# A change to a kernel

A Trainium2 kernel in Tile for eight cores. Each change is traced through the code before it is run; then its result is given, and at the end why.

## The inputs

From the reference program:

~~~python
kernel_name = 'mk_macaron_d1_jaxref_r8_aba1bb'
~~~

The reference program's inputs, by name, type and shape, before any split over the cores:

~~~text
L0_attn_x: bfloat16 [16, 256, 128]
L0_attn_w_q: bfloat16 [16, 128, 64]
L0_attn_w_k: bfloat16 [16, 128, 64]
L0_attn_w_v: bfloat16 [16, 128, 64]
L0_attn_w_o: bfloat16 [1024, 128]
L0_ffn_gate_weight: bfloat16 [8, 128]
L0_ffn_ln_gamma: bfloat16 [128]
L0_ffn_ln_beta: bfloat16 [128]
L0_ffn_wi: bfloat16 [8, 128, 512]
L0_ffn_wo: bfloat16 [8, 512, 128]
L0_ffn_conf_w1: bfloat16 [64, 128]
L0_ffn_conf_b1: bfloat16 [64]
L0_ffn_conf_w2: bfloat16 [1, 64]
L0_ffn_conf_b2: bfloat16 [1]
L0_ffn_comp_w: bfloat16 [1, 128]
L0_ffn_comp_b: bfloat16 [1]
~~~

## The kernel

This version passes the check below.

~~~python
import concourse.bass as bass
import concourse.tile as tile
from concourse import mybir
from concourse.libnrt import get_dma_mask_from_physical, logical_to_physical_core_id
from concourse.masks import make_identity
F32 = mybir.dt.float32
BF = mybir.dt.bfloat16
F16 = mybir.dt.float16
ALU = mybir.AluOpType
ACTF = mybir.ActivationFunctionType
AX = mybir.AxisListType
EPS = 1e-5
NE = 8
CAP = 256
NSLOT = 1024
LIM = 128
BIG = 16384.0
RLO, RHI = 1e-30, 1e30
I32 = mybir.dt.int32
ALL = [list(range(8))]
def input_shard_spec():
    return {"L0_attn_x": (("core_a", "core_b", "hbm"), None, None)}
def kernel(tc, ins, outs):
    nc = tc.nc
    ins = {k: v[tuple(slice(None) for _ in v.shape)] for k, v in ins.items()}
    outs = [o[tuple(slice(None) for _ in o.shape)] for o in outs]
    V, S, T, G = nc.vector, nc.scalar, nc.tensor, nc.gpsimd
    with (
        tc.sbuf_pool(name="cst", bufs=1) as cst,
        tc.sbuf_pool(name="wk", bufs=1) as wk,
        tc.sbuf_pool(name="rot", bufs=2) as rot,
        tc.psum_pool(name="pa", bufs=1) as pa,
        tc.psum_pool(name="pb", bufs=1) as pb,
        tc.manual_schedule(engines={mybir.EngineType.PE, mybir.EngineType.Activation, mybir.EngineType.DVE}),
    ):
        def psA(k, dtype=F32, w=1024):
            return pa.tile([128, w], dtype, name=f"psA{k}", tag=f"psA{k}", offset=4096 * k)
        def psE(k):
            return pa.tile([128, 512], F32, name=f"psE{k}", tag=f"psE{k}", offset=2048 * k)
        def psB(k, dtype=F32, w=512):
            return pb.tile([128, w], dtype, name=f"psB{k}", tag=f"psB{k}")
        X = wk.tile([128, 4, 128], BF, name="X")
        gw = cst.tile([10, 128], BF, name="gw")
        nc.sync.dma_start(out=X[:].rearrange("p (b r) h -> p b r h", b=2),
                          in_=ins["L0_attn_x"].rearrange("b (p r) h -> p b r h", r=2))
        nc.scalar.dma_start(out=gw[0:8, :], in_=ins["L0_ffn_gate_weight"])
        nc.scalar.dma_start(out=gw[8:9, :], in_=ins["L0_ffn_ln_gamma"].rearrange("(o h) -> o h", o=1))
        nc.sync.dma_start(out=gw[9:10, :], in_=ins["L0_ffn_ln_beta"].rearrange("(o h) -> o h", o=1))
        WI = cst.tile([128, NE, 512], BF, name="WI")
        WO = cst.tile([128, NE, 4, 128], BF, name="WO")
        nc.sync.dma_start(out=WI[:], in_=ins["L0_ffn_wi"].rearrange("e h i -> h e i"))
        nc.sync.dma_start(out=WO[:], in_=ins["L0_ffn_wo"].rearrange("e (p c) h -> p e c h", c=4))
        WQ = cst.tile([128, 16, 64], BF, name="WQ")
        WK = cst.tile([128, 16, 64], BF, name="WK")
        WV = cst.tile([128, 16, 64], BF, name="WV")
        WP = cst.tile([128, 8, 128], BF, name="WP")
        WIv = WI[:].rearrange("h e (i c) -> h e i c", c=4)
        S.preload_act_table_set("natural_log_exp_and_others")
        ones = cst.tile([128, 512], BF, name="ones")
        V.memset(ones[:], 1.0)
        eps1 = cst.tile([128, 1], F32, name="eps1")
        V.memset(eps1[:], EPS)
        eps2 = cst.tile([128, 1], F32, name="eps2")
        V.memset(eps2[:], EPS * EPS)
        pid = V.partition_id()
        idb = cst.tile([128, 128], BF, name="idb")
        make_identity(nc, idb[:])
        tie = cst.tile([128, NE], F32, name="tie")
        G.iota(tie[:], pattern=[[1, NE]], base=0, channel_multiplier=0, allow_small_or_imprecise_dtypes=True)
        us = cst.tile([128, 128], BF, name="us")
        G.affine_select(out=us[:], in_=ones[:, 0:128], pattern=[[1, 128]], compare_op=ALU.is_gt, fill=0.0,
                        base=0, channel_multiplier=-1)
        ui = cst.tile([128, 128], BF, name="ui")
        G.affine_select(out=ui[:], in_=ones[:, 0:128], pattern=[[1, 128]], compare_op=ALU.is_ge, fill=0.0,
                        base=0, channel_multiplier=-1)
        usb = cst.tile([128, 128], BF, name="usb")
        G.affine_select(out=usb[:], in_=us[:], pattern=[[1, 128]], compare_op=ALU.not_equal, fill=-BIG,
                        base=0, channel_multiplier=-1)
        c1 = cst.tile([128, 16], BF, name="c1")
        G.memset(c1[:], 1.0 / 128)
        bigc = cst.tile([128, 32], BF, name="bigc")
        G.memset(bigc[:], BIG / 128)
        ec = cst.tile([128, 2, 8], BF, name="ec")
        G.iota(ec[:], pattern=[[0, 2], [1, 8]], base=0, channel_multiplier=0, allow_small_or_imprecise_dtypes=True)
        class Moe:
            pass
        def warm(n, k, w=512):
            p = psB(k)
            for _ in range(n):
                T.matmul(p[:, 0:w], ones[:, 0:128], ones[:, 0:w], start=True, stop=True)
        def m_new(x, nm, banks=None):
            M = Moe()
            M.x, M.nm, M.bk = x, nm, banks
            for f in ("st", "mv", "r", "nb", "xn", "xnT", "mx", "oh", "base", "pl", "pr", "cnt", "rx", "pd"):
                setattr(M, f, {})
            M.rkd = []
            M.rkt = wk.tile([128, 4, 8], F32, name=nm + "rkt")
            M.gkt = wk.tile([128, 4], F32, name=nm + "gkt")
            M.slot = wk.tile([128, 4], F32, name=nm + "slot")
            M.dt = wk.tile([128, 4, 8], F32, name=nm + "dt")
            return M
        def tl(M, f, b, shape, dt=F32):
            if b in getattr(M, f):
                return getattr(M, f)[b]
            t = wk.tile(shape, dt, name=f"{M.nm}{f}{b}")
            getattr(M, f)[b] = t
            return t
        def m_stat(M, b, i):
            if i == 0:
                tl(M, "st", b, [128, 2, 6])
                tl(M, "mv", b, [128, 2, 2])
            V.bn_stats(out=M.st[b][:, i, :], in_=M.x[b][:, i, :])
            if i == 1:
                for k in range(2):
                    V.bn_aggr(out=M.mv[b][:, k, :], in_=M.st[b][:, k, :])
        def m_rs(M, b, two=True):
            a = wk.tile([128, 2], F32, name=f"{M.nm}a{b}")
            if two:
                S.activation(a[:], M.mv[b][:, :, 1], ACTF.Ln, scale=1.0 + EPS, bias=eps2[:])
            else:
                S.activation(a[:], M.mv[b][:, :, 1], ACTF.Ln, bias=eps1[:])
            S.activation(tl(M, "rx", b, [128, 2])[:], a[:], ACTF.Exp, scale=-0.5)
            if not two:
                M.r[b] = M.rx[b]
        def m_r1(M, b):
            a = wk.tile([128, 2], F32, name=f"{M.nm}a1{b}")
            S.activation(a[:], M.mv[b][:, :, 1], ACTF.Ln, bias=eps1[:])
            S.activation(tl(M, "r", b, [128, 2])[:], a[:], ACTF.Exp, scale=-0.5)
        def m_xn(M, b, engines):
            r, mv = M.rx[b], M.mv[b]
            xn = tl(M, "xn", b, [128, 2, 128], BF)
            if "S" in engines:
                nb = tl(M, "nb", b, [128, 2])
                V.scalar_tensor_tensor(out=nb[:], in0=mv[:, :, 0], scalar=-1.0, in1=r[:], op0=ALU.mult,
                                       op1=ALU.mult)
            for i in range(2):
                if engines[i] == "S":
                    S.activation(xn[:, i, :], M.x[b][:, i, :], ACTF.Identity, scale=r[:, i:i + 1],
                                 bias=nb[:, i:i + 1])
                else:
                    (V if engines[i] == "V" else G).tensor_scalar(
                        out=xn[:, i, :], in0=M.x[b][:, i, :], scalar1=mv[:, i, 0:1], scalar2=r[:, i:i + 1],
                        op0=ALU.subtract, op1=ALU.mult)
        def m_tr(M, b, k):
            pt = psB(k, BF, 1024)
            for i in range(2):
                T.transpose(pt[:, i * 128:(i + 1) * 128], M.xn[b][:, i, :], idb[:])
            xnT = tl(M, "xnT", b, [128, 256], BF)
            V.tensor_copy(xnT[:], pt[:, 0:256])
        def mm(o, l, rr, st=False, last=False):
            T.matmul(o, l, rr, start=st, stop=last, skip_group_check=True)
        def m_logit(M, b, k):
            pl = M.pl[b] = psB(k)
            for i, g in enumerate((bh, bl)):
                mm(pl[:, 0:16], ones[:, 0:128], g[:].rearrange("p j e -> p (j e)"), st=i == 0)
            for i in range(2):
                for g in (gh, gl):
                    mm(pl[:, 8 * i:8 * i + 8], M.xnT[b][:, i * 128:(i + 1) * 128], g[:], last=g is gl)
        def b8(t2):
            return t2.unsqueeze(2).to_broadcast([128, 2, 8])
        def be(t8):
            return t8.unsqueeze(1).to_broadcast([128, 2, 8])
        def m_top(M, b):
            L = M.pl[b][:, 0:16].rearrange("p (j e) -> p j e", j=2)
            mx = tl(M, "mx", b, [128, 2])
            V.tensor_reduce(out=mx[:], in_=L, axis=AX.X, op=ALU.max)
            oh = tl(M, "oh", b, [128, 2, 8], BF)
            V.tensor_tensor(out=oh[:], in0=L, in1=b8(mx[:]), op=ALU.is_ge)
            d = M.dt[:, 2 * b:2 * b + 2, :]
            V.tensor_tensor(out=d, in0=L, in1=b8(mx[:]), op=ALU.subtract)
            S.activation(d, d, ACTF.Exp)
        def m_rank0(M, b, k):
            pr = M.pr[b] = psB(k)
            mm(pr[:, 0:32], ones[:, 0:128], bigc[:], st=True)
            mm(pr[:, 16:32].rearrange("p (j e) -> p j e", j=2), ones[:, 0:128], ec[:])
            mm(pr[:, 16:32], ones[:, 0:128], c1[:])
            if b == 1:
                for q in range(2):
                    mm(pr[:, 0:32].rearrange("p (g e) -> p g e", g=4), ones[:, 0:128],
                       M.oh[0][:, q, :].unsqueeze(1).to_broadcast([128, 4, 8]))
        def m_rank(M, b, k=None):
            pr = M.pr[b]
            oh = M.oh[b]
            both = pr[:, 0:32].rearrange("p (r j e) -> p r j e", r=2, j=2)
            mm(pr[:, 0:32].rearrange("p (r f) -> p r f", r=2), usb[:],
               oh[:].rearrange("p j e -> p (j e)").unsqueeze(1).to_broadcast([128, 2, 16]))
            mm(both[:, :, 0, :], us[:], be(oh[:, 1, :]))
            mm(both[:, :, 1, :], ui[:], be(oh[:, 0, :]), last=True)
            if b == 1:
                pc = psB(k)
                for q in range(4):
                    mm(pc[:, 0:8], ones[:, 0:128], M.oh[q // 2][:, q % 2, :], st=q == 0, last=q == 3)
                S.copy(tl(M, "cnt", 0, [128, 8])[:], pc[:, 0:8])
        def m_slot(M, b):
            pr = M.pr[b]
            m4 = wk.tile([128, 4], F32, name=f"{M.nm}sl{b}")
            V.tensor_reduce(out=m4[:], in_=pr[:, 0:32].rearrange("p (g e) -> p g e", g=4), axis=AX.X, op=ALU.min)
            if b == 1:
                M.over = wk.tile([128, 1], F32, name=M.nm + "ov")
                V.tensor_reduce(out=M.over[:], in_=M.cnt[0][:], axis=AX.X, op=ALU.max)
            V.scalar_tensor_tensor(out=M.slot[:, 2 * b:2 * b + 2], in0=m4[:, 0:2], scalar=float(LIM), in1=m4[:, 2:4],
                                   op0=ALU.is_lt, op1=ALU.mult)
            if b == 1:
                M.flag = wk.tile([128, 1], I32, name=M.nm + "flag")
                V.tensor_scalar(out=M.flag[:], in0=M.over[:], scalar1=float(LIM), scalar2=None, op0=ALU.is_gt)
                M.s16 = wk.tile([128, 4], F16, name=M.nm + "s16")
                V.tensor_copy(M.s16[:], M.slot[:])
        def m_rk(M, b):
            V.tensor_copy(M.rkt[:, 2 * b:2 * b + 2, :], M.pr[b][:, 0:16].rearrange("p (j e) -> p j e", j=2))
        def m_base(M, b):
            hr = wk.tile([128, 2, 2], F32, name=f"{M.nm}hr{b}")
            G.tensor_scalar(out=hr[:, 0, :], in0=M.r[b][:, 0:2], scalar1=0.5, scalar2=1.0, op0=ALU.mult, op1=ALU.add)
            G.tensor_tensor(out=hr[:, 1, :], in0=M.mv[b][:, :, 0], in1=M.r[b][:, 0:2], op=ALU.mult)
            G.tensor_scalar(out=hr[:, 1, :], in0=hr[:, 1, :], scalar1=-0.5, scalar2=None, op0=ALU.mult)
            base = tl(M, "base", b, [128, 2, 128])
            for i in range(2):
                G.tensor_scalar(out=base[:, i, :], in0=M.x[b][:, i, :], scalar1=hr[:, 0, i:i + 1],
                                scalar2=hr[:, 1, i:i + 1], op0=ALU.mult, op1=ALU.add)
        def m_dsel(M, hf, j, eng=V):
            eng.tensor_scalar(out=M.D[:, hf, j, :], in0=iota[:, hf * 512:(hf + 1) * 512],
                            scalar1=M.slot[:, j:j + 1], scalar2=None, op0=ALU.is_equal)
        def m_disp(M, hf, j):
            if j == 0:
                M.pd[hf] = psB(M.bk[hf])
            T.matmul(M.pd[hf][:], M.xn[j // 2][:, j % 2, :], M.D[:, hf, j, :], start=j == 0, stop=j == 3)
        def second(M):
            r2 = wk.tile([128, 4, 8], F32, name="o_r2", tag="o_r2")
            for b in range(2):
                rb = r2[:, 2 * b:2 * b + 2, :]
                V.tensor_scalar(out=rb, in0=M.rkt[:, 2 * b:2 * b + 2, :], scalar1=float(LIM - 1), scalar2=0.0, op0=ALU.subtract,
                                op1=ALU.max)
                V.tensor_tensor(out=rb, in0=rb, in1=M.oh[b][:], op=ALU.mult)
            with tc.For_i(0, NE, 1) as e:
                s2 = wk.tile([128, 4], F32, name="o_s2", tag="o_s2")
                V.tensor_copy(s2[:], r2[:, :, bass.ds(e, 1)].rearrange("p j o -> p (j o)"))
                D2 = wk.tile([128, 4, 128], BF, name="o_D2", tag="o_D2")
                p2 = psB(M.bk[2])
                c2 = psA(1, BF, 2048)
                for j in range(4):
                    V.tensor_scalar(out=D2[:, j, :], in0=iota[:, 0:128], scalar1=s2[:, j:j + 1], scalar2=None,
                                    op0=ALU.is_equal)
                    T.matmul(p2[:, 0:128], M.xn[j // 2][:, j % 2, :], D2[:, j, :], start=j == 0, stop=j == 3)
                for j in range(4):
                    T.transpose(c2[:, j * 128:(j + 1) * 128], D2[:, j, :], idb[:])
                C2 = wk.tile([128, 512], BF, name="o_C2", tag="o_C2")
                V.tensor_copy(C2[:], c2[:, 0:512])
                X2 = wk.tile([128, 128], BF, name="o_X2", tag="o_X2")
                V.tensor_scalar(out=X2[:], in0=p2[:, 0:128], scalar1=gam, scalar2=bet, op0=ALU.mult, op1=ALU.add)
                wi2 = wk.tile([128, 512], BF, name="o_wi", tag="o_wi")
                V.tensor_copy(wi2[:], WI[:, bass.ds(e, 1), :].rearrange("h o i -> h (o i)"))
                wo2 = wk.tile([128, 4, 128], BF, name="o_wo", tag="o_wo")
                V.tensor_copy(wo2[:], WO[:, bass.ds(e, 1), :, :].rearrange("p o c h -> p (o c) h"))
                wi2v = wi2[:].rearrange("h (i c) -> h i c", c=4)
                h2 = psA(0)
                for c in range(4):
                    T.matmul(h2[:, c * 128:(c + 1) * 128], wi2v[:, :, c], X2[:], start=True, stop=True)
                H2 = wk.tile([128, 4, 128], BF, name="o_H2", tag="o_H2")
                S.activation(H2[:].rearrange("p c t -> p (c t)"), h2[:, 0:512], ACTF.Gelu)
                o2 = p2[:, 128:256]
                for c in range(4):
                    T.matmul(o2, H2[:, c, :], wo2[:, c, :], start=c == 0, stop=c == 3)
                e2 = wk.tile([128, 128], BF, name="o_e2", tag="o_e2")
                V.tensor_copy(e2[:], o2)
                q2 = h2
                for j in range(4):
                    T.matmul(q2[:, j * 128:(j + 1) * 128], C2[:, j * 128:(j + 1) * 128], e2[:], start=True, stop=True)
                for j in range(4):
                    V.scalar_tensor_tensor(out=M.base[j // 2][:, j % 2, :], in0=q2[:, j * 128:(j + 1) * 128],
                                           scalar=M.gkt[:, j:j + 1], in1=M.base[j // 2][:, j % 2, :], op0=ALU.mult, op1=ALU.add)
        def m_alloc(M):
            M.D = wk.tile([128, 2, 4, 512], BF, name="D", tag="D")
            M.XT = [wk.tile([128, w], BF, name=f"XT{i}", tag=f"XT{i}") for i, w in enumerate((256, 256, 256, 256))]
            M.C = wk.tile([128, NE, 512], BF, name="C", tag="C")
        def m_main(M, emit, done, last=False):
            nm = M.nm
            D, XT, C = M.D, M.XT, M.C
            cnt = M.cnt[0]
            every = wk.tile([128, 8, 8], F32, name=nm + "every")
            with tc.collective(replica_groups=ALL, shared_outs=[every[:]], sems=1) as cc:
                (rs,) = cc.sems
                cc.remote_dma_broadcast_einops(every[:], cnt[:], remote_sem=rs, repeat="R p e -> S p R e")
                cc.wait_inc(rs, 16, acquire=[every[:]])
            S.preload_act_table(ACTF.Gelu)
            phs, eos, pos = {}, {}, {}
            sm = wk.tile([128, 4], F32, name=nm + "sm")
            off = wk.tile([128, 8], F32, name=nm + "off")
            em = wk.tile([128, 8, 8], F32, name=nm + "em")
            wt = wk.tile([128, 4], F32, name=nm + "wt")
            gr = wk.tile([128, 4, 8], F32, name=nm + "gr")
            def onehots(k):
                for e in (2 * k, 2 * k + 1):
                    V.tensor_scalar(out=C[:, e, :], in0=bc[:], scalar1=pidx[:, e:e + 1], scalar2=None, op0=ALU.is_equal)
            def gates(k):
                if k == 0:
                    V.tensor_reduce(out=sm[:], in_=M.dt[:], axis=AX.X, op=ALU.add)
                    V.tensor_tensor(out=em[:], in0=every[:].rearrange("p r e -> p e r"),
                                    in1=mask[:].unsqueeze(1).to_broadcast([128, 8, 8]), op=ALU.mult)
                elif k == 1:
                    V.reciprocal(wt[:], sm[:])
                    V.tensor_reduce(out=off[:], in_=em[:], axis=AX.X, op=ALU.add)
                elif k == 2:
                    V.tensor_tensor(out=gr[:], in0=M.rkt[:], in1=off[:].unsqueeze(1).to_broadcast([128, 4, 8]),
                                    op=ALU.add)
                    V.tensor_scalar(out=gr[:], in0=gr[:], scalar1=float(CAP), scalar2=0.5, op0=ALU.is_lt, op1=ALU.mult)
                else:
                    V.tensor_reduce(out=M.gkt[:], in_=gr[:], axis=AX.X, op=ALU.add)
                    V.tensor_tensor(out=M.gkt[:], in0=M.gkt[:], in1=wt[:], op=ALU.mult)
            def ffn1(e):
                ph = phs[e] = psE(e % 4)
                for c in range(4):
                    T.matmul(ph[:, c * 128:(c + 1) * 128], WIv[:, e, :, c], XT[e // 2][:, (e % 2) * 128:(e % 2 + 1) * 128],
                             start=True, stop=True)
                H = Hs[e] = rot.tile([128, 4, 128], BF, name="H", bufs=6)
                S.activation(H[:].rearrange("p c t -> p (c t)"), ph[:], ACTF.Gelu)
            Hs = {}
            def ffn2(e):
                if e % 2 == 0:
                    pos[e // 2] = psB(M.bk[2 + e // 2 % 2])
                po = pos[e // 2]
                for c in range(4):
                    T.matmul(po[:, (e % 2) * 128:(e % 2 + 1) * 128], Hs[e][:, c, :], WO[:, e, c, :],
                             start=c == 0, stop=c == 3)
            def evac(k):
                eo = eos[k] = rot.tile([128, 256], BF, name="eo", bufs=3)
                V.tensor_copy(eo[:], pos[k][:, 0:256])
            def disp(js, hf):
                js = [j for j in js if (hf, j) not in done]
                for j in js:
                    m_dsel(M, hf, j)
                return js
            for j in disp(range(4), 0):
                m_disp(M, 0, j)
            pbc = psB(M.bk[3], F16, 1024)
            for j in range(4):
                T.transpose(pbc[:, j * 128:(j + 1) * 128], M.s16[:, j:j + 1].to_broadcast([128, 128]), id16[:])
            bc = wk.tile([128, 512], F16, name=nm + "bc")
            for b in range(2):
                if b not in M.rkd:
                    m_rk(M, b)
            more = nc.values_load(M.flag[0:1, 0:1], min_val=0, max_val=1)
            def xt(k):
                S.activation(XT[k][:], M.pd[0][:, k * 256:(k + 1) * 256], ACTF.Identity, scale=gam, bias=bet)
            xt(0)
            for b in range(2):
                if b not in M.base:
                    m_base(M, b)
            with tc.If(more > 0):
                for k in range(4):
                    gates(k)
                second(M)
            js = disp(range(4), 1)
            for j in js[:2]:
                m_disp(M, 1, j)
            xt(1)
            ffn1(0)
            for j in js[2:]:
                m_disp(M, 1, j)
            ffn1(1)
            V.tensor_copy(bc[:], pbc[:, 0:512])
            onehots(0)
            for k in (2, 3):
                V.tensor_scalar(out=XT[k][:], in0=M.pd[1][:, (k - 2) * 256:(k - 1) * 256], scalar1=gam, scalar2=bet,
                                op0=ALU.mult, op1=ALU.add)
            ffn1(2)
            ffn1(3)
            onehots(1)
            ffn2(0)
            ffn1(4)
            ffn2(1)
            ffn1(5)
            evac(0)
            onehots(2)
            ffn2(2)
            ffn1(6)
            ffn2(3)
            ffn1(7)
            gates(0)
            evac(1)
            gates(1)
            onehots(3)
            pcs = [psB(M.bk[0]), psB(M.bk[1])]
            def comb(k, b):
                for i in range(2):
                    for a in range(2):
                        j = 2 * b + i
                        T.matmul(pcs[b][:, i * 128:(i + 1) * 128], C[:, 2 * k + a, j * 128:(j + 1) * 128],
                                 eos[k][:, a * 128:(a + 1) * 128], start=(k == 0 and a == 0 and i == 0),
                                 stop=(k == 3 and a == 1), skip_group_check=True)
            comb(0, 0)
            comb(0, 1)
            ffn2(4)
            ffn2(5)
            evac(2)
            gates(2)
            ffn2(6)
            ffn2(7)
            evac(3)
            gates(3)
            comb(1, 0)
            comb(1, 1)
            comb(2, 0)
            comb(3, 0)
            comb(2, 1)
            comb(3, 1)
            if not last:
                S.preload_act_table_set("natural_log_exp_and_others")
            for b in range(2):
                for i in range(2):
                    emit(2 * b + i, pcs[b][:, i * 128:(i + 1) * 128], M.gkt[:, 2 * b + i:2 * b + i + 1], M.base[b][:, i, :])
        M1 = m_new([X[:, 0:2, :], X[:, 2:4, :]], "m1", (1, 3, 2, 0))
        for j in range(4):
            m_stat(M1, j // 2, j % 2)
        pgw = psB(0, BF, 1024)
        T.transpose(pgw[:, 0:10], gw[:], idb[0:10, 0:10])
        gate10 = cst.tile([128, 10], F32, name="gate10")
        S.copy(gate10[:], pgw[:, 0:10])
        gate, gam, bet = gate10[:, 0:8], gate10[:, 8:9], gate10[:, 9:10]
        gg = cst.tile([128, 8], F32, name="gg")
        G.tensor_scalar(out=gg[:], in0=gate, scalar1=gam, scalar2=None, op0=ALU.mult)
        gh = cst.tile([128, 8], BF, name="gh")
        gl = cst.tile([128, 8], BF, name="gl")
        G.tensor_copy(gh[:], gg[:])
        G.tensor_tensor(out=gl[:], in0=gg[:], in1=gh[:], op=ALU.subtract)
        bg = cst.tile([128, 8], F32, name="bg")
        G.tensor_scalar(out=bg[:], in0=gate, scalar1=bet, scalar2=None, op0=ALU.mult)
        G.tensor_scalar(out=tie[:], in0=tie[:], scalar1=-(2.0 ** -24), scalar2=None, op0=ALU.mult)
        G.tensor_tensor(out=bg[:], in0=bg[:], in1=tie[:], op=ALU.add)
        bh = cst.tile([128, 2, 8], BF, name="bh")
        bl = cst.tile([128, 2, 8], BF, name="bl")
        bgb = bg[:].unsqueeze(1).to_broadcast([128, 2, 8])
        G.tensor_copy(bh[:], bgb)
        G.tensor_tensor(out=bl[:], in0=bgb, in1=bh[:], op=ALU.subtract)
        m_rs(M1, 0)
        m_rs(M1, 1)
        iota = cst.tile([128, NSLOT], F16, name="iota")
        G.iota(iota[:], pattern=[[1, NSLOT]], base=1, channel_multiplier=0, allow_small_or_imprecise_dtypes=True)
        id16 = cst.tile([128, 128], F16, name="id16")
        G.tensor_copy(id16[:], idb[:])
        pidx = cst.tile([128, NE], F32, name="pidx")
        G.iota(pidx[:], pattern=[[128, NE]], base=1, channel_multiplier=1, allow_small_or_imprecise_dtypes=True)
        mtab = cst.tile([128, 8, 8], F32, name="mtab")
        G.memset(mtab[:], 1.0)
        G.affine_select(out=mtab[:], in_=mtab[:], pattern=[[1, 8], [-1, 8]], compare_op=ALU.is_gt, fill=0.0,
                        base=0, channel_multiplier=0)
        vaug = wk.tile([128, 4, 16, 65], BF, name="vaug")
        G.memset(vaug[:, :, :, 64:65], 1.0)
        m_xn(M1, 0, "VS")
        m_xn(M1, 1, "VS")
        m_r1(M1, 0)
        m_r1(M1, 1)
        warm(4, 3)
        m_tr(M1, 0, 1)
        m_tr(M1, 1, 2)
        warm(1, 3)
        m_logit(M1, 0, 0)
        m_logit(M1, 1, 1)
        m_rank0(M1, 0, 3)
        m_top(M1, 0)
        m_top(M1, 1)
        warm(1, 2)
        m_rank(M1, 0)
        m_rank0(M1, 1, 2)
        m_rank(M1, 1, 0)
        warm(3, 1)
        mask = cst.tile([128, 8], F32, name="mask")
        V.tensor_copy(mask[:], mtab[:, bass.ds(pid, 1), :].rearrange("p a r -> p (a r)"))
        m_slot(M1, 0)
        m_rk(M1, 0)
        M1.rkd.append(0)
        m_slot(M1, 1)
        for w, src in ((WQ, ins["L0_attn_w_q"].rearrange("h d k -> d h k")),
                       (WK, ins["L0_attn_w_k"].rearrange("h d k -> d h k")),
                       (WV, ins["L0_attn_w_v"].rearrange("h d k -> d h k")),
                       (WP, ins["L0_attn_w_o"].rearrange("(c p) d -> p c d", p=128))):
            V.memset(w[0:1, 0, 0:1], 0.0)
            nc.sync.dma_start(out=w[:], in_=src)
        m_alloc(M1)
        x1 = [wk.tile([128, 2, 128], F32, name=f"x1{b}") for b in range(2)]
        A = m_new(x1, "at")
        def emit1(j, pcj, wkj, basej):
            b, i = divmod(j, 2)
            V.scalar_tensor_tensor(out=x1[b][:, i, :], in0=pcj, scalar=wkj, in1=basej, op0=ALU.mult, op1=ALU.add)
            if i == 1:
                if b == 1:
                    m_xn(A, 0, "VS")
                m_stat(A, b, 0)
                m_stat(A, b, 1)
                m_rs(A, b, two=False)
        m_main(M1, emit1, ())
        base2 = {}
        x2 = [wk.tile([128, 2, 128], F32, name=f"x2{b}") for b in range(2)]
        QK = wk.tile([128, 16, 512], BF, name="QK")
        wqf = WQ[:].rearrange("d h k -> d (h k)")
        wkf = WK[:].rearrange("d h k -> d (h k)")
        wvf = WV[:].rearrange("d h k -> d (h k)")
        def a_base(b):
            hr = wk.tile([128, 2, 2], F32, name=f"athr{b}")
            G.tensor_scalar(out=hr[:, 0, :], in0=A.r[b][:, 0:2], scalar1=1.0, scalar2=None, op0=ALU.add)
            G.tensor_tensor(out=hr[:, 1, :], in0=A.mv[b][:, :, 0], in1=A.r[b][:, 0:2], op=ALU.mult)
            G.tensor_scalar(out=hr[:, 1, :], in0=hr[:, 1, :], scalar1=-1.0, scalar2=None, op0=ALU.mult)
            bs = base2[b] = wk.tile([128, 2, 128], F32, name=f"base2{b}")
            for i in range(2):
                G.tensor_scalar(out=bs[:, i, :], in0=x1[b][:, i, :], scalar1=hr[:, 0, i:i + 1],
                                scalar2=hr[:, 1, i:i + 1], op0=ALU.mult, op1=ALU.add)
        def vproj(j, hf):
            p = psB(3)
            T.matmul(p[:], A.xnT[j // 2][:, (j % 2) * 128:(j % 2 + 1) * 128], wvf[:, hf * 512:(hf + 1) * 512],
                     start=True, stop=True)
            S.copy(vaug[:, j, hf * 8:(hf + 1) * 8, 0:64], p[:].rearrange("p (h k) -> p h k", h=8))
        def qkproj(u):
            b, hp = divmod(u, 8)
            p = psB(0 if u == 0 else 2)
            ps = (p, psB(1) if u == 0 else p)
            for i, w in enumerate((wqf, wkf)):
                T.matmul(ps[i][:, i * 256:(i + 1) * 256], w[:, hp * 128:(hp + 1) * 128], A.xnT[b][:], start=True,
                         stop=True)
            if u == 0:
                V.tensor_copy(QK[:, u, 0:256], ps[0][:, 0:256])
                S.copy(QK[:, u, 256:512], ps[1][:, 256:512])
            else:
                V.tensor_copy(QK[:, u, :], p[:])
        PTs, zns, zts, paccs = {}, {}, {}, {}
        rcs = wk.tile([128, 16, 4], F32, name="rcs")
        def score(u):
            ps = psA(u % 2)
            for mi in range(2):
                for a in range(2):
                    T.matmul(ps[:, a * 512 + mi * 256:a * 512 + mi * 256 + 256],
                             QK[64 * a:64 * a + 64, u, 256 + mi * 128:256 + mi * 128 + 128],
                             QK[64 * a:64 * a + 64, u, 0:256], start=True, stop=True)
            PT = PTs[u] = rot.tile([128, 2, 2, 256], BF, name="PT", bufs=3)
            S.activation(PT[:].rearrange("p a m q -> p (a m q)"), ps[:], ACTF.Exp, scale=0.125)
        def pv(u, mid=None):
            b, hp = divmod(u, 8)
            PT = PTs[u]
            pz = psB(u % 2)
            for qt in range(2):
                for a in range(2):
                    o = (qt * 2 + a) * 65
                    for mi in range(2):
                        T.matmul(pz[:, o:o + 65], PT[:, a, mi, qt * 128:(qt + 1) * 128],
                                 vaug[:, 2 * b + mi, 2 * hp + a, :], start=mi == 0, stop=mi == 1)
            pzv = pz[:, 0:260].rearrange("p (g k) -> p g k", g=4)
            rc = rcs[:, u, :]
            V.reciprocal(rc, pzv[:, :, 64])
            if mid:
                mid()
            if hp % 2 == 0:
                zns[u // 2] = rot.tile([128, 2, 256], BF, name="zn", bufs=3)
            V.tensor_tensor(out=zns[u // 2][:, :, (hp % 2) * 128:(hp % 2 + 1) * 128].rearrange(
                                "p q (a k) -> p q a k", a=2),
                            in0=pzv[:, :, 0:64].rearrange("p (q a) k -> p q a k", q=2),
                            in1=rc.rearrange("p (q a) -> p q a", q=2).unsqueeze(3).to_broadcast([128, 2, 2, 64]),
                            op=ALU.mult)
        def ztr(g, k, on_act=False):
            pzt = psB(k, BF, 1024)
            for qt in range(2):
                for c in range(2):
                    T.transpose(pzt[:, (qt * 2 + c) * 128:(qt * 2 + c + 1) * 128],
                                zns[g][:, qt, c * 128:(c + 1) * 128], idb[:])
            zT = zts[g] = rot.tile([128, 512], BF, name="zT", bufs=6)
            (S.copy if on_act else V.tensor_copy)(zT[:], pzt[:, 0:512])
        def zproj(g):
            b, k = divmod(g, 4)
            if k == 0:
                paccs[b] = psB(0 if b else 2)
            po = paccs[b]
            for qt in range(2):
                for c in range(2):
                    mm(po[:, qt * 128:(qt + 1) * 128], zts[g][:, (qt * 2 + c) * 128:(qt * 2 + c + 1) * 128],
                       WP[:, 2 * k + c, :], st=k == 0 and c == 0 and qt == 0, last=k == 3 and c == 1)
        M3 = m_new(x2, "m3", (0, 3, 2, 1))
        fin = [wk.tile([128, 7, 256], BF, name=f"fin{b}") for b in range(2)]
        def clear_fin(k):
            for f in fin:
                V.memset(f[0:1, k, 0:1], 0.0)
                G.memset(f[:, k, :], 0.0)
        def zout(b, *its):
            for i in its or range(2):
                V.tensor_tensor(out=x2[b][:, i, :], in0=paccs[b][:, i * 128:(i + 1) * 128], in1=base2[b][:, i, :],
                                op=ALU.add)
        def attn_max():
            QKF = QK[:].rearrange("p u t -> p (u t)")
            VF = vaug[:].rearrange("p j h k -> p j (h k)")
            Z2 = wk.tile([128, 4, 1024], BF, name="g_Z")
            with tc.For_i(0, 8, 1) as hp:
                qk = wk.tile([128, 2, 512], BF, name="g_q", tag="g_q")
                vd = wk.tile([128, 4, 130], BF, name="g_v", tag="g_v")
                for b in range(2):
                    V.tensor_copy(qk[:, b, :], QKF[:, bass.ds(hp * 512 + b * 4096, 512)])
                V.tensor_copy(vd[:], VF[:, :, bass.ds(hp * 130, 130)])
                for b in range(2):
                    for a in range(2):
                        for qt in range(2):
                            p = slice(64 * a, 64 * a + 64)
                            ps = psB(2)
                            T.matmul(ps[:, 0:256], qk[p, b, qt * 128:qt * 128 + 128],
                                     qk[p, b, 256:512], start=True, stop=True)
                            nm = wk.tile([128, 1], F32, name="g_nm", tag="g_nm")
                            V.tensor_reduce(out=nm[:], in_=ps[:, 0:256], axis=AX.X, op=ALU.max)
                            V.tensor_scalar(out=nm[:], in0=nm[:], scalar1=-0.125, scalar2=None, op0=ALU.mult)
                            P = wk.tile([128, 256], BF, name="g_P", tag="g_P")
                            S.activation(P[:], ps[:, 0:256], ACTF.Exp, scale=0.125, bias=nm[:])
                            pt = psB(3, BF, 1024)
                            for mi in range(2):
                                T.transpose(pt[:, mi * 128:(mi + 1) * 128], P[:, mi * 128:(mi + 1) * 128], idb[:])
                            PT = wk.tile([128, 256], BF, name="g_PT", tag="g_PT")
                            V.tensor_copy(PT[:], pt[:, 0:256])
                            pz = psB(0)
                            for mi in range(2):
                                T.matmul(pz[:, 0:65], PT[:, mi * 128:(mi + 1) * 128],
                                         vd[:, 2 * b + mi, a * 65:a * 65 + 65],
                                         start=mi == 0, stop=mi == 1)
                            rc = wk.tile([128, 1], F32, name="g_rc", tag="g_rc")
                            V.reciprocal(rc[:], pz[:, 64:65])
                            V.tensor_scalar(out=Z2[:, 2 * b + qt, bass.ds(hp * 128 + a * 64, 64)],
                                            in0=pz[:, 0:64], scalar1=rc[:], scalar2=None, op0=ALU.mult)
            for j in range(4):
                zt = wk.tile([128, 1024], BF, name="g_zt", tag="g_zt")
                pt = psB(3, BF, 1024)
                for c in range(8):
                    T.transpose(pt[:, c * 128:(c + 1) * 128], Z2[:, j, c * 128:(c + 1) * 128], idb[:])
                V.tensor_copy(zt[:], pt[:])
                po = psB(0)
                for c in range(8):
                    T.matmul(po[:, 0:128], zt[:, c * 128:(c + 1) * 128], WP[:, c, :], start=c == 0, stop=c == 7)
                V.tensor_tensor(out=x2[j // 2][:, j % 2, :], in0=po[:, 0:128], in1=base2[j // 2][:, j % 2, :], op=ALU.add)
        m_xn(A, 1, "GG")
        warm(5, 3)
        m_tr(A, 0, 2)
        warm(1, 3)
        qkproj(0)
        vproj(0, 0)
        qkproj(1)
        score(0)
        vproj(1, 0)
        qkproj(2)
        a_base(0)
        a_base(1)
        mids = {1: (0, 1), 3: (1, 1), 5: (2, 0), 7: (3, 0), 9: (2, 1), 11: (3, 1)}
        todo = {
            2: [lambda: clear_fin(0), lambda: clear_fin(1)],
            4: [lambda: clear_fin(2)],
            5: [lambda: clear_fin(3)],
            6: [lambda: clear_fin(4)],
            7: [lambda: clear_fin(5)],
            8: [lambda: clear_fin(6)],
            13: [lambda: zproj(0), lambda: zproj(1)],
            14: [lambda: zproj(2), lambda: zproj(3)],
            15: [lambda: m_alloc(M3)],
        }
        for u in range(16):
            if u + 1 < 16:
                score(u + 1)
            if u in mids:
                vproj(*mids[u])
            def mid():
                if u >= 4 and u % 2 == 0:
                    ztr((u - 4) // 2, 3)
                if u == 2:
                    m_tr(A, 1, 3)
                if u + 3 < 16:
                    qkproj(u + 3)
                if u == 15:
                    zout(0, 0)
            if u > 0:
                pv(u - 1, mid)
            else:
                mid()
            for f in todo.get(u, ()):
                f()
        inr = wk.tile([128, 64], BF, name="inr")
        aflag = wk.tile([128, 1], I32, name="aflag")
        def in_range():
            rcf = rcs[:].rearrange("p u g -> p (u g)")
            V.tensor_scalar(out=inr[:], in0=rcf, scalar1=RLO, scalar2=None, op0=ALU.is_ge)
            V.scalar_tensor_tensor(out=inr[:], in0=rcf, scalar=RHI, in1=inr[:], op0=ALU.is_le, op1=ALU.mult)
        pv(15, lambda: zout(0, 1))
        ztr(6, 3, True)
        m_stat(M3, 0, 0)
        m_stat(M3, 0, 1)
        m_rs(M3, 0)
        zproj(4)
        ztr(7, 3)
        in_range()
        m_xn(M3, 0, "SG")
        m_r1(M3, 0)
        m_base(M3, 0)
        zproj(5)
        zproj(6)
        zproj(7)
        pok = psB(1)
        T.matmul(pok[:, 0:64], ones[:, 0:128], inr[:], start=True, stop=True)
        zout(1)
        lowest = wk.tile([128, 1], F32, name="lowest")
        V.tensor_reduce(out=lowest[:], in_=pok[:, 0:64], axis=AX.X, op=ALU.min)
        m_stat(M3, 1, 0)
        V.tensor_scalar(out=aflag[:], in0=lowest[:], scalar1=127.5, scalar2=None, op0=ALU.is_lt)
        m_tr(M3, 0, 2)
        warm(4, 1)
        m_stat(M3, 1, 1)
        m_rs(M3, 1)
        unsafe = nc.values_load(aflag[0:1, 0:1], min_val=0, max_val=1)
        with tc.If(unsafe > 0):
            attn_max()
            for b in range(2):
                m_stat(M3, b, 0)
                m_stat(M3, b, 1)
                m_rs(M3, b)
            m_xn(M3, 0, "SG")
            m_tr(M3, 0, 2)
            m_r1(M3, 0)
            m_base(M3, 0)
        m_logit(M3, 0, 2)
        m_rank0(M3, 0, 3)
        m_xn(M3, 1, "VS")
        m_top(M3, 0)
        m_rank(M3, 0)
        warm(2, 0)
        m_r1(M3, 1)
        m_tr(M3, 1, 1)
        m_rank0(M3, 1, 2)
        m_slot(M3, 0)
        m_dsel(M3, 0, 0, G)
        m_logit(M3, 1, 1)
        warm(1, 0)
        m_top(M3, 1)
        m_dsel(M3, 0, 1)
        m_rank(M3, 1, 1)
        m_rk(M3, 0)
        warm(1, 0)
        m_disp(M3, 0, 0)
        m_disp(M3, 0, 1)
        m_slot(M3, 1)
        x3 = [wk.tile([128, 2, 128], BF, name=f"x3{b}") for b in range(2)]
        def emit3(j, pcj, wkj, basej):
            V.scalar_tensor_tensor(out=x3[j // 2][:, j % 2, :], in0=pcj, scalar=wkj, in1=basej, op0=ALU.mult, op1=ALU.add)
        M3.rkd.append(0)
        m_main(M3, emit3, ((0, 0), (0, 1)), last=True)
        o = outs[0].rearrange("(r b) (p a) h -> p r b (a h)", b=2, a=2)
        with tc.collective(replica_groups=ALL, shared_outs=[fin[0][:], fin[1][:]], sems=2) as cc:
            for arm in tc.SwitchCoreId([mybir.EngineType.Pool], n=128):
                rank = arm.logical % 8
                phys = [logical_to_physical_core_id(arm.logical - rank + q) for q in range(8)]
                masks = [get_dma_mask_from_physical(phys[q], phys[0]) for q in range(8)]
                if rank:
                    for b in range(2):
                        cc.remote_dma(fin[b][:, rank - 1, :], x3[b][:].rearrange("p j h -> p (j h)"),
                                      remote_sem=cc.sems[b], pid=phys[0] % 8, routing_id=arm.pa.rid,
                                      dma_engine_mask=masks[rank])
                else:
                    cc.wait_entry_barrier(synchronizes=[fin[0][:], fin[1][:]])
                    for b in range(2):
                        cc.wait_inc(cc.sems[b], sum(bin(m).count("1") for m in masks[1:]), acquire=[fin[b][:]])
        for b in range(2):
            nc.scalar.dma_start(out=o[:, 0, b], in_=x3[b][:].rearrange("p a h -> p (a h)"))
        for b in range(2):
            nc.sync.dma_start(out=o[:, 1:8, b], in_=fin[b][:])
~~~

## The check

Each version is built for the chip and then run in the instruction-level simulator with its race detector on. The run must end, and the outputs must be finite and agree with the reference within bounds. A version can fail by a data race, a semaphore race, a deadlock, NaN or inf, wrong values, a read of memory that it has not written, or a refusal by the build. The simulator fills memory that was never written with NaN and refuses most reads of bytes that still belong to an earlier tile. Tile gives a tile its slot at its first write; tiles of one tag take their slots in the order in which the code first writes them, while other ready work may be reordered; a deadlock over slots is found when the kernel is built. The race detector takes semaphore waits and drains, with what follows from them, as order. Queue order serves between TensorE's matmuls and transposes, except in the row-tile case below; on another engine it does not order a compute instruction's write after an earlier compute instruction's read, whatever the distance. It also counts as data races, when nothing orders them, two engines on one PSUM bank and 32-partition quadrant, reads included; two matmuls from different row tiles of one tiling mode into one bank and quadrant; and two Pool instructions in which different Q7 cores both read or both write the same 16 partitions, the cores being counted from each operand's start partition. A wait on an engine's compute instruction covers its earlier compute instructions. Most reads of SBUF or PSUM bytes last written under another tensor's name are refused, padding included.

## Change 1, to the kernel above

~~~diff
--- before.py
+++ after.py
@@ -715,23 +715,23 @@
         m_rank0(M3, 0, 3)
         m_xn(M3, 1, "VS")
         m_top(M3, 0)
+        warm(1, 0)
+        m_tr(M3, 1, 1)
         m_rank(M3, 0)
-        warm(2, 0)
         m_r1(M3, 1)
-        m_tr(M3, 1, 1)
+        warm(1, 0)
         m_rank0(M3, 1, 2)
         m_slot(M3, 0)
-        m_dsel(M3, 0, 0, G)
         m_logit(M3, 1, 1)
-        warm(1, 0)
+        warm(2, 0)
         m_top(M3, 1)
+        m_dsel(M3, 0, 0)
+        m_rank(M3, 1, 1)
+        m_disp(M3, 0, 0)
+        warm(2, 1)
+        m_slot(M3, 1)
         m_dsel(M3, 0, 1)
-        m_rank(M3, 1, 1)
-        m_rk(M3, 0)
-        warm(1, 0)
-        m_disp(M3, 0, 0)
         m_disp(M3, 0, 1)
-        m_slot(M3, 1)
         x3 = [wk.tile([128, 2, 128], BF, name=f"x3{b}") for b in range(2)]
         def emit3(j, pcj, wkj, basej):
             V.scalar_tensor_tensor(out=x3[j // 2][:, j % 2, :], in0=pcj, scalar=wkj, in1=basej, op0=ALU.mult, op1=ALU.add)
~~~

### Trace

1. The diff has one hunk, in the M3 routing section.
   - `m_tr(M3, 1, 1)` moves up before `m_rank(M3, 0)`, after a new `warm(1, 0)` (psB banks 1 and 0).
   - The warms are redistributed as `warm(1, 0)`, `warm(2, 0)` and, new, `warm(2, 1)`.
   - `m_dsel(M3, 0, 0, G)` becomes `m_dsel(M3, 0, 0)` on Vector, later, after `m_top(M3, 1)`.
   - `m_dsel(M3, 0, 1)` moves after `m_slot(M3, 1)`, and the two `m_disp` calls are split.
   - `m_rk(M3, 0)` is dropped: tile `m3rkt`, columns 0:2, source `pr[0]` on bank 3.

2. Bank 0. Does `warm(1, 0)` displace a live tile? The last holder is `paccs[1]`, read by `zout(1)` long before, or `po` in `attn_max`, which is read inside the If. Then come the warms, and `m_disp(M3, 0, 0)` takes `psB(M.bk[0])` with bk = (0, 3, 2, 1), so bank 0. No `warm(_, 0)` follows it; the warm after it is `warm(2, 1)`. `pd[0]` survives until `xt(0)` and `xt(1)`.

3. Bank 1, in written order:
   - `warm(4, 1)` leaves a tile that nobody reads.
   - `m_tr(M3, 1, 1)` writes `pt`, and `V.tensor_copy(xnT[:], pt[:, 0:256])` reads it.
   - `m_logit(M3, 1, 1)` writes `pl[1]`, read twice on Vector by `m_top(M3, 1)`.
   - `m_rank(M3, 1, 1)` writes `pc`, read by `S.copy(tl(M, "cnt", 0, ...))`.
   - `warm(2, 1)` follows, then `pbc` in `m_main`.
   
   Each holder's reader is written before the next holder, so a slot cycle does not arise, and Tile orders each release.

4. Is `xn[1]` ready for the earlier transpose? `m_xn(M3, 1, "VS")` is written above it, and Tile tracks the dependency. `oh[0]`, used by `m_rank(M3, 0)`, comes from `m_top(M3, 0)`, also above. `m_rank0(M3, 1, 2)` takes bank 2 after `m_top(M3, 0)` has read `pl[0]` there.

5. Are the dsel operands sound? `m_dsel(M3, 0, 0)` reads `M.slot[:, 0:1]`, written by `m_slot(M3, 0)` earlier. The F16 `iota` and a float32 per-partition scalar are the operands that `m_main` already gives Vector for other columns. D was allocated by `m_alloc(M3)` at u = 15. `m_disp` for j = 0 opens the group on bank 0; `warm(2, 1)` opens another on bank 1, so its start flag clears only bank 1's bits, as the Trainium skill's PSUM page describes for the zero region. j = 1 then adds properly, and j = 2 and 3 come in `m_main`.

6. Who writes `m3rkt[:, 0:2, :]` now? `m_new` allocates `M.rkt` with name `nm + "rkt"`, so M3's tile is its own and M1's `m1rkt` does not supply it. The only writer is `m_rk`: `V.tensor_copy(M.rkt[:, 2 * b:2 * b + 2, :], ...)`. The direct call for b = 0 is gone. The remaining candidate is `m_main`: `for b in range(2): if b not in M.rkd: m_rk(M, b)`.

7. What is `M.rkd` on entry? `m_new` sets `M.rkd = []`. The line `M3.rkd.append(0)` stands just before `m_main(M3, emit3, ...)`, after the hunk's last context line, so it is untouched. With rkd = [0], trip b = 0 skips and trip b = 1 writes columns 2:4 only. M1 is unlike this: its `m_rk(M1, 0)` still precedes its append.

8. Who reads columns 0:2? `gates(2)`, called unconditionally after `evac(2)`: `V.tensor_tensor(out=gr[:], in0=M.rkt[:], in1=off[:]...)` covers all four columns, hence 16 elements per partition that were never written. `second(M)` reads them too, but only when `more > 0`. No memset of rkt exists.

9. What surfaces? The bytes are either never written, so filled with NaN, or still another tile's. The sum would put NaN into `gr`; the following `is_lt` might turn it into 0 and give zero gates for blocks 0 and 1. All of that follows from the unwritten read, which comes first and happens on every schedule.

10. Weighing: the bank, slot and dispatch order closes everywhere. The one fault is the lost `m_rk(M3, 0)` while `M3.rkd.append(0)` still declares it done. The forecast is a read of unwritten memory at `gates(2)` of the second MoE; a report as NaN is the nearest alternative, and wrong values a more distant one.

Verdict before the run: it reads memory that it has not written, or goes out of bounds (chance of passing: 3 in 100).

### Result

The version read memory that it had not written, or went out of bounds.

~~~text
concourse.bass_interp.WorkerFailure: Worker process crashed during simulation: 1 (exit code 1), 2 (exit code 1), 3 (exit code 1), 4 (exit code 1), 5 (exit code 1), 7 (exit code 1), 8 (exit code 1)
Worker 1 raised RuntimeError: Attempt to read data for sbuf tensor m3rkt_659 (id: 124) accessed memory that's partially uninitialized
(The other workers' errors are in this exception's `raised`, and on stderr.)
~~~

## Trying a fix

Steps 6 to 8 found it: `m3rkt_659` in the message is M3's `M.rkt`, whose columns 0:2 lost their only writer, `m_rk(M3, 0)`, while `M3.rkd.append(0)` still marks block 0 done. A repair has to supply that write after `m_rank(M3, 0)` and before bank 3 passes to `pd[1]`.

~~~diff
--- before.py
+++ after.py
@@ -728,4 +728,5 @@
         m_dsel(M3, 0, 0)
         m_rank(M3, 1, 1)
+        m_rk(M3, 0)
         m_disp(M3, 0, 0)
         warm(2, 1)
~~~

The restored copy writes `m3rkt` columns 0:2 from `pr[0]` on bank 3, and `m_main` writes columns 2:4, so `gates(2)` reads only written bytes. Bank 3 is next taken by `pd[1]` in `m_main`, written later, so no slot cycle arises. The remaining risk is a second fault in the reordered warms on bank 1 or in the split dispatch group, which the early crash could have hidden; the banks and their readers appear in order. Chance of passing: 93 in 100.

The patched version passed the check.

The run confirms that the unwritten read is gone and that no second fault showed in the reordered section; the patched version was not run on a chip. The patch cures the fault: columns 0:2 get their copy again. It gives up one line of the change, the dropped `m_rk(M3, 0)`. By the code, deleting `M3.rkd.append(0)` would mend it too, since `m_main` then makes the copy before it writes `pd[1]`.

## Why change 1 failed

A call whose work is still needed may be dropped only if other code does that work, and a flag that reports the work as done must not make that code skip it. Here the rule comes from `if b not in M.rkd: m_rk(M, b)` in `m_main`. Before the change the direct call stood above the append, so the flag told the truth.

A chip would be harmed too (not run): `gr` would come from leftover SBUF bytes, so the under-`CAP` test for half of the tokens, and with it their gates, would be arbitrary.

The trace in hindsight. The trace reached the real cause; steps 6 to 8 decided it, and they hold. The message settles step 10's weighing of an unwritten read against NaN: the read is refused first. Step 9's "or still another tile's" is also settled, by "partially uninitialized". Step 3's order of holders on bank 1 and step 4's on bank 2 agree with the code, and the patched version, which keeps that order, passed. Step 3 miscounts one thing: `m_top(M3, 1)` reads `pl[1]` three times on Vector (the max, `is_ge` and `subtract`), not twice; all three reads are written before the next holder, so its conclusion stands.

To carry over. When a reordering drops a call that fills part of a tile, check the bookkeeping that tells later code the part is already filled, here `rkd`, and confirm that every column of a whole-tile read still has a writer.
